# A change to a kernel

A Trainium2 kernel in raw Bass. Each change is traced through the code before it is run; then its result is given, and at the end why.

## The inputs

The reference program's inputs, by name, type and shape:

~~~text
x: float32 [4, 256, 256]
ctx_2048: float32 [4, 1601, 256]
pos_BxS2: int32 [4, 1601]
itok_BxS_4096_4607: int32 [4, 256]
mask_BxS2_bk0: bool [4, 1601]
L0_attn_qn_g: float32 [256]
L0_attn_qn_b: float32 [256]
L0_attn_kvn_g: float32 [256]
L0_attn_kvn_b: float32 [256]
L0_attn_Wq: float32 [256, 256]
L0_attn_bq: float32 [256]
L0_attn_Wkv: float32 [256, 512]
L0_attn_bkv: float32 [512]
L0_attn_Wo: float32 [256, 256]
L0_attn_bo: float32 [256]
L0_attn_ln_g: float32 [16]
L0_attn_ln_b: float32 [16]
L0_ffn_w_fc: float32 [1024, 256]
L0_ffn_w_proj: float32 [256, 1024]
L1_attn_norm_scale: float32 [256]
L1_attn_conv_w: float32 [256, 1, 4]
L1_attn_conv_b: float32 [256]
L1_attn_in_proj_w: float32 [768, 256]
L1_attn_dt_bias: float32 [256]
L1_attn_head_mix: float32 [16, 16]
L1_attn_out_proj_w: float32 [256, 256]
L1_xattn_Wq: float32 [2048, 256]
L1_xattn_Wk: float32 [512, 256]
L1_xattn_Wv: float32 [512, 256]
L1_xattn_Wo: float32 [256, 2048]
L1_xattn_q_norm_w: float32 [128]
L1_xattn_k_norm_w: float32 [128]
L1_ffn_w_gate: float32 [256, 8]
L1_ffn_wi_0: float32 [8, 256, 128]
L1_ffn_wi_1: float32 [8, 256, 128]
L1_ffn_wo: float32 [8, 128, 256]
~~~

## The kernel

This version passes the check below. Parts that the changes do not touch are left out, as marked.

~~~python
import math
from contextlib import ExitStack
import numpy as np
import concourse.bass as bass
from concourse import mybir
ALU = mybir.AluOpType
ACT = mybir.ActivationFunctionType
F32 = mybir.dt.float32
BF16 = mybir.dt.bfloat16
F16 = mybir.dt.float16
I32 = mybir.dt.int32
U32 = mybir.dt.uint32
U8 = mybir.dt.uint8
AX_X = mybir.AxisListType.X
P = 128
BATCH, SEQ, DM = 4, 256, 256
QT = SEQ // P
TILES = BATCH * QT
TOK = BATCH * SEQ
DC = DM // P
CTX = 1601
HEADS = 16
# ... lines 23 to 36 left out
    def sb(self, name, shape, dt=F32):
        return self.ctx.enter_context(self.nc.sbuf_tensor(f"{self.name}_{name}", shape, dt))
    def banks(self):
        return self.ctx.enter_context(self.nc.psum_tensor(f"{self.name}_banks", [P, 8, 512], F32))
    def sem(self, name):
        s = self.ctx.enter_context(self.nc.semaphore(f"{self.name}_{name}"))
        self.numbers.append(s.num)
        return s
    def rewind(self):
        numbers, runs = sorted(self.numbers), []
# ... lines 47 to 51 left out
        for first, end in runs:
# ... lines 53 to 55 left out
    def link(ins):
        done[0] += 1
        ins.then_inc(sem, 1)
        engine.wait_ge(sem, done[0])
# ... lines 60 to 62 left out
        last = nc.vector.bn_stats(stats[:, t, :], x[:, t, :])
    link(last)
    for t in range(TILES):
        last = nc.vector.bn_aggr(mean_var[:, t, :], stats[:, t, :])
    link(last)
def bcast(ap, axis, n):
    shape = list(ap.shape)
    shape.insert(axis, n)
    return ap.unsqueeze(axis).to_broadcast(shape)
def self_attention(nc, x, const, w):
    with Stage(nc, "self") as st:
        sb, sem = st.sb, st.sem
        ps = st.banks()
        PAD = 32
# ... lines 77 to 93 left out
        mean_var = sb("mean_var", [P, TILES, 2])
        rs = sb("rs", [P, 4, TILES])
        size = sb("size", [P, 3, TILES])
        xn = sb("xn", [P, TILES, DM])
# ... lines 98 to 117 left out
        x_loaded, loaded, late_loaded, out_loaded = sem("x_loaded"), sem("weights_loaded"), sem("causal_loaded"), sem("out_weights_loaded")
        bias_added, zeroed, ident_ready = sem("bias_added"), sem("zeroed"), sem("ident_ready")
        dve_step, rs_ready, rs_done = sem("dve_step"), sem("rs_ready"), sem("rs_done")
        size_ready, size_done, turn_ready = sem("size_ready"), sem("size_done"), sem("turn_ready")
        xn_ready, xt_ready, qin_ready, kvin_ready = sem("xn_ready"), sem("xt_ready"), sem("qin_ready"), sem("kvin_ready")
# ... lines 123 to 128 left out
        out_ready, out_taken = sem("out_ready"), sem("out_taken")
        with nc.Block() as block:
# ... lines 131 to 180 left out
            def _(ve):
# ... lines 182 to 205 left out
                def take_qkv(t):
                    ve.wait_ge(qkv_ready, t + 1)
                    nc.vector.tensor_tensor(qk[:, t % 2, :], ps[:, 4 + t % 2, :], b_qk[:], ALU.add)
                    ins = nc.vector.tensor_tensor(v[:, t, :, 0:HD0], ps[:, 6 + t % 2, 0:DM].rearrange("p (h d) -> p h d", h=HEADS),
# ... lines 210 to 326 left out
            def _(pe):
# ... lines 328 to 334 left out
                def project(t):
                    pe.wait_ge(qin_ready, t // QT + 1)
                    pe.wait_ge(kvin_ready, t // QT + 1)
                    if t >= 2:
                        pe.wait_ge(qkv_taken, t - 1)
                    tok = slice(t * P, (t + 1) * P)
                    for dst, src, wt in ((ps[:, 4 + t % 2, 0:DM], qin_t, w_qk[:, :, 0:DM]),
                                         (ps[:, 4 + t % 2, DM:2 * DM], kvin_t, w_qk[:, :, DM:2 * DM]),
                                         (ps[:, 6 + t % 2, 0:DM], kvin_t, w_v)):
                        for c in range(DC):
                            last = nc.tensor.matmul(dst, src[:, c, tok], wt[:, c, :], start=(c == 0), stop=(c == DC - 1))
                    last.then_inc(qkv_ready, 1)
# ... lines 347 to 365 left out
                def score(u):
# ... lines 367 to 369 left out
                    for t in range(QT):
                        for i in range(4):
                            rows = slice(PAD * i, PAD * (i + 1))
# ... lines 373 to 424 left out
def memory_attention(nc, x, const, a):
    with Stage(nc, "memory") as st:
        sb, sem = st.sb, st.sem
        ps = st.banks()
# ... lines 429 to 436 left out
        mean_var = sb("mean_var", [P, TILES, 2])
        rs = sb("rs", [P, 6, TILES])
        half = sb("half", [P, TILES])
        xn = sb("xn", [P, TILES, DM])
# ... lines 441 to 453 left out
        dve_step, rs_ready, rs_done = sem("dve_step"), sem("rs_ready"), sem("rs_done")
        xn_ready, xt_ready, xnt_hi, xnt_lo = sem("xn_ready"), sem("xt_ready"), sem("xnt_hi"), sem("xnt_lo")
# ... lines 456 to 467 left out
        with nc.Block() as block:
# ... lines 469 to 510 left out
            def _(ve):
                link = chain(ve, dve_step)
                row_stats(nc, link, x, stats, mean_var)
                nc.vector.tensor_scalar(rs[:, 0, :], mean_var[:, :, 1], 1e-5, None, ALU.add).then_inc(rs_ready, 1)
                ve.wait_ge(rs_done, 2)
                for t in range(TILES):
                    nc.vector.tensor_scalar(xn[:, t, :], x[:, t, :], mean_var[:, t, 0:1], rs[:, 1, t:t + 1],
                                            ALU.subtract, ALU.mult).then_inc(xn_ready, 1)
                for b in range(BATCH):
                    ve.wait_ge(xnt_hi, b + 1)
                    tok = slice(b * SEQ, (b + 1) * SEQ)
                    nc.vector.tensor_tensor(xn_t[1][:, :, tok], ps[:, 4 + b, :].rearrange("p (c n) -> p c n", c=DC), xn_t[0][:, :, tok],
                                            ALU.subtract).then_inc(xnt_lo, 1)
                ve.wait_ge(turned_loaded[0], 16)
                ve.wait_ge(turned_hi, 1)
                nc.vector.tensor_tensor(ctx_t[1][:, 0], raw_t[:, 0], ctx_t[0][:, 0], ALU.subtract).then_inc(turned_lo, 1)
# ... lines 527 to 535 left out
                def rest(t, g):
                    n = TURNS * t + g
                    part, rows, some = turned_probs(t, g)
                    ve.wait_ge(pt_hi, n + 1)
                    nc.vector.tensor_tensor(p_t[1][rows, n % 2, some, :], part, p_t[0][rows, n % 2, some, :], ALU.subtract).then_inc(pt_lo, 1)
# ... lines 541 to 560 left out
            def _(ac):
# ... lines 562 to 577 left out
                def high(t, g):
                    n = TURNS * t + g
                    part, rows, some = turned_probs(t, g)
# ... lines 581 to 583 left out
                    nc.scalar.copy(p_t[0][rows, n % 2, some, :], part).then_inc(pt_hi, 1)
                turned_high(0)
                for b in range(BATCH):
                    ac.wait_ge(xt_ready, b + 1)
# ... lines 588 to 601 left out
            def _(pe):
                for b in range(BATCH):
                    pe.wait_ge(xn_ready, 2 * b + 2)
# ... lines 605 to 608 left out
                    last.then_inc(xt_ready, 1)
# ... lines 610 to 659 left out
def ternary_ffn(nc, x, const, a):
    with Stage(nc, "ffn") as st:
        sb, sem = st.sb, st.sem
        ps = st.banks()
# ... lines 664 to 675 left out
        mean_var = sb("mean_var", [P, TILES, 2])
        rs = sb("rs", [P, 2, TILES])
        half = sb("half", [P, TILES])
        rows = sb("rows", [P, TILES, DM])
# ... lines 680 to 693 left out
        loaded = [sem("fc_loaded"), sem("proj_loaded")]
        dve_step, rs_ready, rs_done = sem("dve_step"), sem("rs_ready"), sem("rs_done")
        ones_ready, sizes_ready, size_spread, sizes_known = sem("ones_ready"), sem("sizes_ready"), sem("size_spread"), sem("sizes_known")
        fc_ready, proj_ready = sem("fc_ready"), sem("proj_ready")
# ... lines 698 to 702 left out
        with nc.Block() as block:
            @block.sync
            def _(sp):
                sp.dma_start(raw[0][:].rearrange("p (c n) -> p c n", c=DC), a["L0_ffn_w_fc"].rearrange("(c p) n -> p c n", p=P)).then_inc(loaded[0], 16)
                sp.dma_start(raw[1][:].rearrange("p (c n) -> p c n", c=FC), a["L0_ffn_w_proj"].rearrange("(c p) n -> p c n", p=P)).then_inc(loaded[1], 16)
            @block.gpsimd
            def _(gp):
# ... lines 710 to 712 left out
                gp.wait_ge(rs_ready, 1)
                nc.gpsimd.tensor_tensor(rs[:, 1, :], rs[:, 0, :], half[:], ALU.pow).then_inc(rs_done, 1)
# ... lines 715 to 726 left out
            def _(ve):
                link = chain(ve, dve_step)
                row_stats(nc, link, x, stats, mean_var)
                nc.vector.tensor_scalar(rs[:, 0, :], mean_var[:, :, 1], 1.0 + 1e-6, 1e-6 * 1e-5, ALU.mult, ALU.add).then_inc(rs_ready, 1)
                ve.wait_ge(rs_done, 1)
                for s in range(2):
# ... lines 733 to 744 left out
                    nc.vector.tensor_scalar(rows[:, some, :], rows[:, some, :], -CLIP, None, ALU.max).then_inc(rows_ready, 1)
# ... lines 746 to 759 left out
                for b in range(BATCH):
                    ve.wait_ge(hi_ready, b + 1)
                    tok = slice(b * SEQ, (b + 1) * SEQ)
                    nc.vector.tensor_tensor(rows_lo[:, :, tok], ps[:, 4 + b, :].rearrange("p (c n) -> p c n", c=DC),
                                            rows_hi[:, :, tok], ALU.subtract).then_inc(lo_ready, 1)
                ternary(1).then_inc(proj_ready, 1)
# ... lines 766 to 776 left out
                def h_rest(t):
                    ve.wait_ge(hhi_ready, t + 1)
                    nc.vector.tensor_tensor(h_lo[:, t % 2], ps[:, 4:6, :].rearrange("p a (c n) -> p (a c) n", n=P),
                                            h_hi[:, t % 2], ALU.subtract).then_inc(hlo_ready, 1)
# ... lines 781 to 798 left out
            def _(ac):
                for i in range(2):
                    ac.wait_ge(loaded[i], 16)
# ... lines 802 to 807 left out
                def gelu(t):
# ... lines 809 to 812 left out
                    nc.scalar.activation(h[:, t % 2, :], ps[:, 2 * (t % 2):2 * (t % 2) + 2, :].rearrange("p a n -> p (a n)"), ACT.Gelu,
                                         scale=up_size[:, t:t + 1], accum_out=hsum[:, t:t + 1]).then_inc(h_ready, 1)
                def centre(t):
# ... lines 816 to 818 left out
                    nc.scalar.activation(off[:, t % 2, :], h[:, t % 2, :], ACT.Identity, bias=hmean[:, t:t + 1]).then_inc(off_ready, 1)
                def square(t):
                    if t >= 2:
                        ac.wait_ge(squared, t - 1)
                    nc.scalar.activation(squares[:, t % 2, :], h[:, t % 2, :], ACT.Square, bias=hmean[:, t:t + 1],
# ... lines 824 to 840 left out
            def _(pe):
                pe.wait_ge(ones_ready, 1)
                for b in range(BATCH):
                    pe.wait_ge(rows_ready, b // QT + 1)
                    for c in range(DC):
                        for q in range(QT):
                            last = nc.tensor.transpose(ps[:, 4 + b, c * SEQ + q * P:c * SEQ + (q + 1) * P],
                                                       rows[:, b * QT + q, c * P:(c + 1) * P], const["ident"][:])
# ... lines 849 to 852 left out
                def up(t):
                    if t >= 2:
                        pe.wait_ge(h_ready, t - 1)
                    tok = slice(t * P, (t + 1) * P)
                    for n in range(2):
                        for k, (part, c) in enumerate((part, c) for part in (rows_hi, rows_lo) for c in range(DC)):
# ... lines 859 to 869 left out
                def down(t):
# ... lines 871 to 874 left out
                    for k, (part, c) in enumerate((part, c) for part in (h_hi, h_lo) for c in range(FC)):
                        last = nc.tensor.matmul(ps[:, 6 + t % 2, 0:DM], part[:, t % 2, c, :], tern[1][:, c, :],
                                                start=(k == 0), stop=(k == 2 * FC - 1))
                    last.then_inc(down_ready, 1)
                pe.wait_ge(fc_ready, 1)
                pe.wait_ge(lo_ready, 1)
                up(0)
                up(1)
                pe.wait_ge(lo_ready, BATCH)
                for t in range(TILES):
                    if t == 1:
                        pe.wait_ge(proj_ready, 1)
                    if t >= 1:
                        down(t - 1)
                    turn(t)
                    if t + 2 < TILES:
                        up(t + 2)
                down(TILES - 1)
def gated_scan(nc, x, const, a, w):
    with Stage(nc, "scan") as st:
        sb, sem = st.sb, st.sem
        ps = st.banks()
# ... lines 897 to 902 stand in the diff
        mix = sb("mix", [P, DC, HEADS])
        same = sb("same", [P, HEADS])
        mixer = sb("mixer", [P, DC, DM])
        norm_scale, conv_b, dt_bias = sb("norm_scale", [P, DC]), sb("conv_b", [P, DC]), sb("dt_bias", [P, DC])
        conv_w = sb("conv_w", [P, DC, TAPS])
# ... lines 908 to 914 stand in the diff
        conv_in = sb("conv_in", [P, DC, BATCH, TAPS - 1 + SEQ])
        acc = sb("acc", [P, DC, BATCH, SEQ])
        xs = sb("xs", [P, DC, TOK])
        keep_chunk = sb("keep_chunk", [P, TOK])
# ... lines 919 to 947 stand in the diff
                for dst, src in (
                    (norm_scale[:], w["norm_scale"]), (conv_w[:], w["conv_w"]), (conv_b[:], w["conv_b"]), (dt_bias[:], w["dt_bias"]),
                    (w_in[:], w["in_proj_w"].rearrange("(c p) n -> p c n", p=P)),
                    (cos[:], a["c_scan_cos"]), (sin[:], a["c_scan_sin"]), (same[:], a["c_scan_same"]),
                    (mix[:], a["mix_rows"]),
                    (w_out[:], w["out_proj_w"].rearrange("(c p) n -> p c n", p=P)),
                ):
                    sp.dma_start(dst, src).then_inc(loaded, 16)
            @block.gpsimd
            def _(gp):
                nc.gpsimd.memset(half[:], -0.5)
                nc.gpsimd.memset(keep_chunk[:], 1.0)
                nc.gpsimd.memset(keep_row[:], 1.0)
# ... lines 961 to 972 stand in the diff
                    s = w_swap[:, c, :].rearrange("p (h s d) -> p h s d", s=2, d=HEADS // 2)
                    nc.gpsimd.tensor_copy(s[:, :, 0, :], v[:, :, 1, :])
                    last = nc.gpsimd.tensor_copy(s[:, :, 1, :], v[:, :, 0, :])
                last.then_inc(swap_ready, 1)
                for c in range(DC):
# ... lines 978 to 1094 stand in the diff
                    pe.wait_ge(xr_ready, 2 * b + 2)
                    for c in range(DC):
                        for q in range(QT):
# ... lines 1098 to 1136 stand in the diff
KT = QT + CTX_TILES
QCOLS = REP * SEQ
CHUNKS = [(s, min(512, KEYS - s)) for s in range(0, KEYS, 512)]
NCH = len(CHUNKS)
H2 = HD // 2
ROUND = 1.5 * 2.0 ** 23
TWO_PI = (6.28125, 0.0019353071693331003, 1.0253131677018246e-11)
HALVES = 2
HALF = QCOLS // HALVES
STEPS = HALVES * KT
GROUPS = BATCH * KVH
ALL = GROUPS * STEPS
UNITS = QT + NCH
EVERY = STEPS // UNITS
AHEAD = 55
EARLY = 9
PIECES = REP * QT * NCH
def rows_of(tile):
    return P if tile < KT - 1 else CTX_REST
def tiles_of(chunk):
    return range(4 * chunk, min(4 * chunk + 4, KT))
def start_of(u):
    return EVERY * u - AHEAD
# ... lines 1160 to 1187 left out
def ctx_span(chunk):
    first = max(4 * chunk - QT, 0)
    return slice(first * P, min((4 * chunk + 4 - QT) * P, CTX))
def half_tables(engine, tab, gain, cos, sin, s):
    cols, n = slice(s * H2, (s + 1) * H2), cos.shape[1]
    engine.tensor_tensor(tab[0][:, :, cols], cos, bcast(gain[:, 0, cols], 1, n), ALU.mult)
    return engine.tensor_tensor(tab[1][:, :, cols], sin, bcast(gain[:, 1, cols], 1, n), ALU.mult)
def count_turns(link, engine, angle, turns, where_f, where, freq):
    wide = list(angle.shape)
    link(engine.tensor_copy(where_f, where))
    link(engine.tensor_tensor(angle, bcast(where_f, 2, wide[2]), bcast(freq, 1, wide[1]), ALU.mult))
    link(engine.tensor_scalar(turns, angle, 1.0 / (2.0 * math.pi), ROUND, ALU.mult, ALU.add))
    return engine.tensor_scalar(turns, turns, ROUND, None, ALU.subtract)
# ... lines 1201 to 1204 left out
def waves(step, engine, sin, cos, angle, turns, half_pi):
    engine.activation(sin, angle, ACT.Sin)
    step(engine.activation(turns, angle, ACT.Abs))
    return engine.activation(cos, turns, ACT.Sin, scale=-1.0, bias=half_pi)
def cross_attention(nc, x, const, a, w):
    with Stage(nc, "cross") as keep:
        sb = keep.sb
# ... lines 1212 to 1222 left out
        own_t = [sb(f"own_t_{part}", [P, DC, TOK], BF16) for part in ("hi", "lo")]
# ... lines 1224 to 1229 left out
        sin = sb("sin", [P, KT, H2])
        cos = angle
        k_tab = [sb(f"k_tab_{f}", [P, KT, HD]) for f in ("cos", "sin")]
        q_tab = [sb(f"q_tab_{f}", [P, QT, HD]) for f in ("cos", "sin")]
        with Stage(nc, "cross_w") as st:
# ... lines 1235 to 1237 left out
            mean_var = st.sb("mean_var", [P, TILES, 2])
            rs = st.sb("rs", [P, 3, TILES])
            weight_loaded = {n: st.sem(f"w_{n}_loaded") for n in "kvqo"}
            small, dve_step, act_step, rs_ready, rs_done, row_ready = (st.sem(s) for s in ("small", "dve_step", "act_step", "rs_ready", "rs_done", "row_ready"))
# ... lines 1242 to 1244 left out
            loaded, high_done = st.sem("loaded"), st.sem("high_done")
# ... lines 1246 to 1251 left out
            with nc.Block() as block:
                @block.sync
                def _(sp):
                    sp.dma_start(where[:], a["positions"][0]).then_inc(small, 16)
                    sp.dma_start(freq[:], a["c_cross_freq"].partition_broadcast(P)).then_inc(small, 16)
                    for gain, src in ((k_gain, "k_norm_w"), (q_gain, "q_norm_w")):
                        sp.dma_start(gain[:, 0, :], w[src].partition_broadcast(P)).then_inc(loaded, 16)
                        sp.dma_start(gain[:, 1, 0:H2], w[src][H2:HD].partition_broadcast(P)).then_inc(loaded, 16)
                        sp.dma_start(gain[:, 1, H2:HD], w[src][0:H2].partition_broadcast(P)).then_inc(loaded, 16)
                    sp.dma_start(own8[:], a["c_cross_own"]).then_inc(loaded, 16)
# ... lines 1262 to 1277 left out
                def _(ac):
                    step = chain(ac, act_step)
                    ac.wait_ge(rs_ready, 1)
                    nc.scalar.activation(rs[:, 1, :], rs[:, 0, :], ACT.Sqrt).then_inc(rs_done, 1)
                    ac.wait_ge(angle_ready, 1)
                    waves(step, nc.scalar, sin[:], cos[:], angle[:], turns[:], const["half_pi"][:]).then_inc(waves_ready, 1)
# ... lines 1284 to 1308 left out
                def _(ve):
                    link = chain(ve, dve_step)
                    row_stats(nc, link, x, stats, mean_var)
                    nc.vector.tensor_scalar(rs[:, 0, :], mean_var[:, :, 1], 1e-5, None, ALU.add).then_inc(rs_ready, 1)
# ... lines 1313 to 1315 left out
                    ve.wait_ge(loaded, 16 * 7)
# ... lines 1317 to 1321 left out
                    for t in range(TILES):
                        nc.vector.tensor_scalar(row[:, t, :], x[:, t, :], mean_var[:, t, 0:1], rs[:, 2, t:t + 1],
                                                ALU.subtract, ALU.mult).then_inc(row_ready, 1)
# ... lines 1325 to 1342 left out
def cross_stream(nc, x, const, a, w_q, w_kv, w_o, k_gain, q_gain, freq, ones, own, half, own_t, in_t, ctx_t,
                 where, where_f, angle, turns, sin, k_tab, q_tab):
    with Stage(nc, "stream") as st:
        sb, sem = st.sb, st.sem
        ps = st.banks()
        cos = angle
# ... lines 1349 to 1367 left out
        acc = sb("acc", [P, 2, QCOLS])
        inv = sb("inv", [P, REP * QT])
        att = [sb(f"att_{part}", [P, REP, SEQ], BF16) for part in ("hi", "lo")]
        projected, squared, v_taken, taken = sem("projected"), sem("squared"), sem("v_taken"), sem("taken")
# ... lines 1372 to 1376 left out
        att_hi, att_lo, out_ready, added = sem("att_hi"), sem("att_lo"), sem("out_ready"), sem("added")
        ctx_loaded, ctx_hi, ctx_ready = sem("ctx_loaded"), sem("ctx_hi"), sem("ctx_ready")
        where_loaded, pool_step, turns_ready, angle_step, angle_ready = (sem(s) for s in ("where_loaded", "pool_step", "turns_ready", "angle_step", "angle_ready"))
        act_step, waves_ready, q_tab_ready, k_tab_ready = sem("act_step"), sem("waves_ready"), sem("q_tab_ready"), sem("k_tab_ready")
# ... lines 1381 to 1432 left out
        with nc.Block() as block:
# ... lines 1434 to 1443 left out
            def _(pe):
                def matmuls(out, tile, b, moving, terms):
                    order = [(one, two, c) for one, two in ((0, 0), (0, 1), (1, 0)) for c in range(DC)]
                    for n in terms:
                        one, two, c = order[n]
                        if tile < QT:
                            rows = own_t[one][:, c, (QT * b + tile) * P:(QT * b + tile + 1) * P]
                        else:
                            rows = in_t[one][:, c, (tile - QT) * P:(tile - QT + 1) * P]
# ... lines 1453 to 1458 left out
                def project(u, e):
                    g, i, chunk = unit(u)
                    b, k = divmod(g, KVH)
                    if i < QT:
                        if e == 0:
                            wait_part(u, 0)
                        if e < 2:
                            last = matmuls(ps[:, bank_of(u, 0), :], i, b, lambda two, c: w_q[two][:, c, k * 512:(k + 1) * 512],
                                           range(3 * e, 3 * e + 3))
                        if e == 1:
                            last.then_inc(projected, 1)
                        return
                    if e >= width(u):
                        return
                    n, z = divmod(e, 2)
                    if z == 0:
                        wait_part(u, n)
                    if e == 0 and k == 0 and b >= 1:
                        pe.wait_ge(ctx_ready, NCH * (b - 1) + chunk + 1)
                    last = matmuls(ps[:, bank_of(u, n), z * 2 * HD:(z + 1) * 2 * HD], tiles_of(chunk)[e], b,
                                   lambda two, c: w_kv[two][:, c, k].rearrange("p e d -> p (e d)"), range(3 * DC))
                    if z == 1 or e == width(u) - 1:
                        last.then_inc(projected, 1)
# ... lines 1482 to 1500 left out
                def score(step):
# ... lines 1502 to 1506 left out
                    if step >= 2:
                        pe.wait_ge(lowered_ready, step - 1)
# ... lines 1509 to 1808 left out
def expert_ffn(nc, x, const, a, w):
    with Stage(nc, "moe") as st:
        sb, sem = st.sb, st.sem
        ps = st.banks()
        E, M = 8, 128
        PAIRS = [slice(e, e + 2) for e in range(0, E, 2)]
# ... lines 1815 to 1821 left out
        mean_var = sb("mean_var", [P, TILES, 2])
        rs = sb("rs", [P, 6, TILES])
        half = sb("half", [P, TILES])
        xn = sb("xn", [P, TILES, DM])
# ... lines 1826 to 1829 left out
        which = sb("which", [P, TILES, E], U32)
# ... lines 1831 to 1835 left out
        inner = sb("inner", [P, 2, 512])
# ... lines 1837 to 1839 left out
        dve_step, rs_ready, rs_done = sem("dve_step"), sem("rs_ready"), sem("rs_done")
        xn_ready, xt_ready, xnt_ready, xnt_lo = sem("xn_ready"), sem("xt_ready"), sem("xnt_ready"), sem("xnt_lo")
# ... lines 1842 to 1844 left out
        with nc.Block() as block:
# ... lines 1846 to 1855 left out
            def _(gp):
                nc.gpsimd.memset(half[:], -0.5).then_inc(rs_done, 1)
                gp.wait_ge(rs_done, 1)
                def pair_rest(p):
                    pair = PAIRS[p]
# ... lines 1861 to 2015 left out
    w.update(cos=a["c_self_cos"], sin=a["c_self_sin"], causal=a["c_self_causal"], x=a["x"], ident=a["c_ident"])
# ... lines 2017 to 2105 left out
~~~

## The check

Each version is built for the chip and then run in the instruction-level simulator with its race detector on. The run must end, and the outputs must be finite and agree with the reference within bounds. A version can fail by a data race, a semaphore race, a deadlock, NaN or inf, wrong values, a read of memory that it has not written, or a refusal by the build. The simulator fills memory that was never written with NaN and refuses most reads of bytes that still belong to an earlier tile.

## Change 1, to the kernel above

~~~diff
--- before.py
+++ after.py
@@ -897,6 +897,8 @@
         CHUNK, TAPS = 32, 4
         NC = SEQ // CHUNK
         RUNS = BATCH * NC
+        PAIR_ROWS = BATCH // 2
+        PROJECTED = ((0, "dt"), (1, "dt"), (0, "v"), (0, "swap"), (1, "v"), (1, "swap"), (0, "gate"), (1, "gate"))
         w_in = sb("w_in", [P, DC, 3 * DM])
         w_swap = sb("w_swap", [P, DC, DM])
         w_out = sb("w_out", [P, DC, DM])
@@ -908,7 +910,7 @@
         cos, sin = sb("cos", [P, SEQ]), sb("sin", [P, SEQ])
         stats = sb("stats", [P, TILES, 6])
         mean_var = sb("mean_var", [P, TILES, 2])
-        rs = sb("rs", [P, 6, TILES])
+        rs = sb("rs", [P, 4, TILES])
         half = sb("half", [P, TILES])
         xn = sb("xn", [P, TILES, DM])
         xr = sb("xr", [P, TILES, DM])
@@ -919,29 +921,35 @@
         keep_row = sb("keep_row", [P, RUNS])
         dt = sb("dt", [P, DC, TOK])
         v_in = sb("v_in", [P, DC, TOK])
-        v_sin = sb("v_sin", [P, TOK])
-        gate = sb("gate", [P, DC, TOK])
+        v_sin = sb("v_sin", [P, DC, TOK])
         decay = sb("decay", [P, DC, TOK])
         since = sb("since", [P, DC, TOK])
-        grow = sb("grow", [P, TOK])
         local = sb("local", [P, DC, TOK])
-        shrink = sb("shrink", [P, TOK])
-        runs = sb("runs", [P, 8, RUNS])
-        final = sb("final", [P, DC, TOK])
-        y = sb("y", [P, DC, TOK])
+        runs = sb("runs", [P, DC, 8, RUNS])
+        grow = conv_in[:].rearrange("p c b n -> p (c b n)")[:, 0:DC * TOK].rearrange("p (c n) -> p c n", c=DC)
+        shrink, gate = v_sin, dt
+        final = xr[:].rearrange("p t n -> p (t n)").rearrange("p (c n) -> p c n", c=DC)
+        y = acc[:].rearrange("p c b n -> p c (b n)")
         loaded = sem("weights_loaded")
         dve_step, rs_ready, rs_done, masks_ready = sem("dve_step"), sem("rs_ready"), sem("rs_done"), sem("masks_ready")
-        xr_ready, xt_ready, xt_taken, conv_done, xs_ready = sem("xr_ready"), sem("xt_ready"), sem("xt_taken"), sem("conv_done"), sem("xs_ready")
-        swap_ready, proj_ready, dt_in, dt_ln, act_step = sem("swap_ready"), sem("proj_ready"), sem("dt_in"), sem("dt_ln"), sem("act_step")
-        proj_taken, gate_ready = sem("proj_taken"), sem("gate_ready")
+        xr_ready, xt_ready, scaled, conv_done, xs_ready = sem("xr_ready"), sem("xt_ready"), sem("scaled"), sem("conv_done"), sem("xs_ready")
+        swap_ready, proj_ready, dt_in, dt_exp, dt_ln, act_step = sem("swap_ready"), sem("proj_ready"), sem("dt_in"), sem("dt_exp"), sem("dt_ln"), sem("act_step")
+        v_taken, swap_taken, v_turned, gate_ready = sem("v_taken"), sem("swap_taken"), sem("v_turned"), sem("gate_ready")
         since_ready, grow_ready, shrink_ready, runs_ready, runs_exp = sem("since_ready"), sem("grow_ready"), sem("shrink_ready"), sem("runs_ready"), sem("runs_exp")
-        decay_used, decay_exp, final_ready = sem("decay_used"), sem("decay_exp"), sem("final_ready")
-        normed_added = sem("normed_added")
+        decay_exp, seen_ready = sem("decay_exp"), sem("seen_ready")
+        final_sum = [sem(f"final_sum_{c}") for c in range(2)]
+        xn_ready, normed_added = sem("xn_ready"), sem("normed_added")
         mixed, y_ready, out_ready, out_taken = sem("mixed"), sem("y_ready"), sem("out_ready"), sem("out_taken")
         def pair(j):
             return ps[:, 2 * (j % 4):2 * (j % 4) + 2, :].rearrange("p a n -> p (a n)")
+        def projected(c, name):
+            return pair(PROJECTED.index((c, name)))
         def chunks(ap):
             return ap.rearrange("p (k n) -> p k n", n=CHUNK)
+        def first(ap):
+            return ap.rearrange("p (b k) -> p b k", b=BATCH)
+        def by_row(ap):
+            return ap.rearrange("p (b n) -> p b n", b=BATCH)
         with nc.Block() as block:
             @block.sync
             def _(sp):
@@ -961,12 +969,10 @@
                 nc.gpsimd.memset(conv_in[:, :, :, 0:TAPS - 1], 0.0).then_inc(masks_ready, 1)
                 gp.wait_ge(masks_ready, 1)
                 nc.gpsimd.memset(chunks(keep_chunk[:])[:, :, 0:1], 0.0)
-                nc.gpsimd.memset(keep_row[:].rearrange("p (b k) -> p b k", b=BATCH)[:, :, 0:1], 0.0).then_inc(masks_ready, 1)
+                nc.gpsimd.memset(first(keep_row[:])[:, :, 0:1], 0.0).then_inc(masks_ready, 1)
                 for i in range(2):
                     gp.wait_ge(rs_ready, i + 1)
                     nc.gpsimd.tensor_tensor(rs[:, 2 * i + 1, :], rs[:, 2 * i, :], half[:], ALU.pow).then_inc(rs_done, 1)
-                gp.wait_ge(xr_ready, TILES)
-                nc.gpsimd.tensor_tensor(x[:], x[:], xn[:], ALU.add).then_inc(normed_added, 1)
                 gp.wait_ge(loaded, 160)
                 for c in range(DC):
                     v = w_in[:, c, DM:2 * DM].rearrange("p (h s d) -> p h s d", s=2, d=HEADS // 2)
@@ -978,117 +984,150 @@
                     last = nc.gpsimd.tensor_tensor(mixer[:, c, :].rearrange("p (m d) -> p m d", m=HEADS),
                                                    bcast(mix[:, c, :], 2, HEADS), bcast(same[:], 1, HEADS), ALU.mult)
                 last.then_inc(swap_ready, 1)
+                for c in range(DC):
+                    gp.wait_ge(v_taken, c + 1)
+                    gp.wait_ge(swap_taken, c + 1)
+                    nc.gpsimd.tensor_tensor(v_in[:, c, :], v_in[:, c, :], v_sin[:, c, :], ALU.add).then_inc(v_turned, 1)
+                gp.wait_ge(seen_ready, 1)
+                nc.gpsimd.tensor_tensor(final[:, 0, :], final[:, 0, :], local[:, 0, :], ALU.add).then_inc(final_sum[0], 1)
+                gp.wait_ge(xn_ready, TILES)
+                nc.gpsimd.tensor_tensor(x[:], x[:], xn[:], ALU.add).then_inc(normed_added, 1)
             @block.vector
             def _(ve):
                 link = chain(ve, dve_step)
                 row_stats(nc, link, x, stats, mean_var)
-                nc.vector.tensor_scalar(rs[:, 0, :], mean_var[:, :, 1], 1e-5, None, ALU.add).then_inc(rs_ready, 1)
+                nc.vector.tensor_scalar(rs[:, 0, :], mean_var[:, :, 1], 1.0 + 1e-6, 1e-6 * 1e-5, ALU.mult, ALU.add).then_inc(rs_ready, 1)
+                nc.vector.tensor_scalar(rs[:, 2, :], mean_var[:, :, 1], 1e-5, None, ALU.add).then_inc(rs_ready, 1)
                 ve.wait_ge(rs_done, 1)
-                link(nc.vector.tensor_tensor(rs[:, 4, :], rs[:, 1, :], rs[:, 1, :], ALU.mult))
-                link(nc.vector.tensor_tensor(rs[:, 5, :], rs[:, 4, :], mean_var[:, :, 1], ALU.mult))
-                nc.vector.tensor_scalar(rs[:, 2, :], rs[:, 5, :], 1e-6, None, ALU.add).then_inc(rs_ready, 1)
                 for t in range(TILES):
-                    last = nc.vector.tensor_scalar(xn[:, t, :], x[:, t, :], mean_var[:, t, 0:1], rs[:, 1, t:t + 1],
-                                                   ALU.subtract, ALU.mult)
-                link(last)
+                    nc.vector.tensor_scalar(xr[:, t, :], x[:, t, :], mean_var[:, t, 0:1], rs[:, 1, t:t + 1],
+                                            ALU.subtract, ALU.mult).then_inc(xr_ready, 1)
+                ve.wait_ge(loaded, 160)
+                ve.wait_ge(masks_ready, 2)
+                for h in range(2):
+                    rows = slice(PAIR_ROWS * h, PAIR_ROWS * (h + 1))
+                    ve.wait_ge(scaled, PAIR_ROWS * (h + 1))
+                    for c in range(DC):
+                        inner = conv_in[:, c, rows, TAPS - 1:]
+                        last = nc.vector.tensor_scalar(inner, inner, 60000.0, -60000.0, ALU.min, ALU.max)
+                    link(last)
+                    for c in range(DC):
+                        link(nc.vector.tensor_scalar(acc[:, c, rows], conv_in[:, c, rows, 0:SEQ], conv_w[:, c, 0:1], None, ALU.mult))
+                        for k in range(1, TAPS):
+                            ins = nc.vector.scalar_tensor_tensor(acc[:, c, rows], conv_in[:, c, rows, k:k + SEQ], conv_w[:, c, k:k + 1],
+                                                                 acc[:, c, rows], ALU.mult, ALU.add)
+                            if k < TAPS - 1:
+                                link(ins)
+                        ins.then_inc(conv_done, 1)
                 ve.wait_ge(rs_done, 2)
                 for t in range(TILES):
-                    nc.vector.tensor_scalar(xr[:, t, :], xn[:, t, :], rs[:, 3, t:t + 1], None, ALU.mult).then_inc(xr_ready, 1)
-                ve.wait_ge(loaded, 160)
-                ve.wait_ge(masks_ready, 2)
-                for b in range(BATCH):
-                    ve.wait_ge(xt_ready, b + 1)
-                    for c in range(DC):
-                        last = nc.vector.tensor_scalar(conv_in[:, c, b, TAPS - 1:], ps[:, b, c * SEQ:(c + 1) * SEQ],
-                                                       norm_scale[:, c:c + 1], 60000.0, ALU.mult, ALU.min)
-                    last.then_inc(xt_taken, 1)
-                ve.wait_ge(xt_taken, BATCH)
-                link(nc.vector.tensor_scalar(conv_in[:], conv_in[:], -60000.0, None, ALU.max))
-                for c in range(DC):
-                    link(nc.vector.tensor_scalar(acc[:, c], conv_in[:, c, :, 0:SEQ], conv_w[:, c, 0:1], None, ALU.mult))
-                    for k in range(1, TAPS):
-                        ins = nc.vector.scalar_tensor_tensor(acc[:, c], conv_in[:, c, :, k:k + SEQ], conv_w[:, c, k:k + 1], acc[:, c],
-                                                             ALU.mult, ALU.add)
-                        if k < TAPS - 1:
-                            link(ins)
-                    ins.then_inc(conv_done, 1)
-                rows = [P, BATCH, SEQ]
-                for c in range(DC):
-                    ve.wait_ge(proj_ready, 4 * c + 1)
-                    ins = nc.vector.tensor_scalar(dt[:, c, :], pair(4 * c), dt_bias[:, c:c + 1], 20.0, ALU.add, ALU.min)
-                    ins.then_inc(dt_in, 1)
-                    by_row = lambda ap: ap.rearrange("p (b n) -> p b n", b=BATCH)
-                    ve.wait_ge(proj_ready, 4 * c + 2)
-                    nc.vector.tensor_tensor(by_row(v_in[:, c, :]), by_row(pair(4 * c + 1)), bcast(cos[:], 1, BATCH), ALU.mult)
-                    ve.wait_ge(proj_ready, 4 * c + 3)
-                    ins = nc.vector.tensor_tensor(by_row(v_sin[:]), by_row(pair(4 * c + 2)), bcast(sin[:], 1, BATCH), ALU.mult)
-                    ins.then_inc(proj_taken, 1)
-                    ve.wait_ge(proj_taken, c + 1)
-                    link(nc.vector.tensor_tensor(v_in[:, c, :], v_in[:, c, :], v_sin[:], ALU.add))
+                    nc.vector.tensor_scalar(xn[:, t, :], x[:, t, :], mean_var[:, t, 0:1], rs[:, 3, t:t + 1],
+                                            ALU.subtract, ALU.mult).then_inc(xn_ready, 1)
+                def wait_projected(c, name):
+                    ve.wait_ge(proj_ready, PROJECTED.index((c, name)) + 1)
+                def take_dt(c):
+                    wait_projected(c, "dt")
+                    nc.vector.tensor_scalar(dt[:, c, :], projected(c, "dt"), dt_bias[:, c:c + 1], 20.0, ALU.add, ALU.min).then_inc(dt_in, 1)
+                def take_v(c):
+                    wait_projected(c, "v")
+                    nc.vector.tensor_tensor(by_row(v_in[:, c, :]), by_row(projected(c, "v")), bcast(cos[:], 1, BATCH), ALU.mult).then_inc(v_taken, 1)
+                    wait_projected(c, "swap")
+                    nc.vector.tensor_tensor(by_row(v_sin[:, c, :]), by_row(projected(c, "swap")), bcast(sin[:], 1, BATCH),
+                                            ALU.mult).then_inc(swap_taken, 1)
+                def fall(c):
                     ve.wait_ge(dt_ln, c + 1)
                     link(nc.vector.tensor_scalar(dt[:, c, :], dt[:, c, :], 0.001, 2.0, ALU.max, ALU.min))
-                    link(nc.vector.tensor_tensor(v_in[:, c, :], v_in[:, c, :], dt[:, c, :], ALU.mult))
                     link(nc.vector.tensor_tensor_scan(decay[:, c, :], keep_chunk[:], dt[:, c, :], 0.0, ALU.mult, ALU.add))
                     link(nc.vector.tensor_scalar(decay[:, c, :], decay[:, c, :], 20.0, None, ALU.min))
                     nc.vector.tensor_tensor(chunks(since[:, c, :]), chunks(decay[:, c, :]),
                                             chunks(decay[:, c, :])[:, :, 0:1].to_broadcast([P, RUNS, CHUNK]),
                                             ALU.subtract).then_inc(since_ready, 1)
+                    ve.wait_ge(v_turned, c + 1)
+                    link(nc.vector.tensor_tensor(v_in[:, c, :], v_in[:, c, :], dt[:, c, :], ALU.mult))
+                def total_of(c):
+                    total = runs[:, c, 0, :]
+                    link(nc.vector.tensor_copy(runs[:, c, 2, :], chunks(decay[:, c, :])[:, :, CHUNK - 1]))
+                    link(nc.vector.tensor_tensor_scan(total, keep_row[:], runs[:, c, 2, :], 0.0, ALU.mult, ALU.add))
+                    link(nc.vector.tensor_scalar(total, total, 80.0, None, ALU.min))
+                    link(nc.vector.tensor_tensor(first(runs[:, c, 3, :]), first(total), first(total)[:, :, 0:1].to_broadcast([P, BATCH, NC]),
+                                                 ALU.subtract))
+                    nc.vector.memset(runs[:, c, 6, :], 0.0)
+                    nc.vector.tensor_scalar(runs[:, c, 3, :], runs[:, c, 3, :], 20.0, None, ALU.min).then_inc(runs_ready, 1)
+                    ve.wait_ge(runs_ready, c + 1)
+                def sum_up(c):
                     ve.wait_ge(grow_ready, c + 1)
-                    link(nc.vector.tensor_tensor(v_in[:, c, :], v_in[:, c, :], grow[:], ALU.mult))
+                    link(nc.vector.tensor_tensor(v_in[:, c, :], v_in[:, c, :], grow[:, c, :], ALU.mult))
                     link(nc.vector.tensor_tensor_scan(local[:, c, :], keep_chunk[:], v_in[:, c, :], 0.0, ALU.mult, ALU.add))
                     ve.wait_ge(shrink_ready, c + 1)
-                    ins = nc.vector.tensor_tensor(local[:, c, :], local[:, c, :], shrink[:], ALU.mult)
-                    ins.then_inc(decay_used, 1)
-                    ve.wait_ge(decay_used, c + 1)
-                    total, seed = runs[:, 0, :], runs[:, 1, :]
-                    first = lambda ap: ap.rearrange("p (b k) -> p b k", b=BATCH)
-                    link(nc.vector.tensor_copy(runs[:, 2, :], chunks(decay[:, c, :])[:, :, CHUNK - 1]))
-                    link(nc.vector.tensor_tensor_scan(total, keep_row[:], runs[:, 2, :], 0.0, ALU.mult, ALU.add))
-                    link(nc.vector.tensor_scalar(total, total, 80.0, None, ALU.min))
-                    link(nc.vector.tensor_tensor(first(runs[:, 3, :]), first(total), first(total)[:, :, 0:1].to_broadcast([P, BATCH, NC]),
-                                                 ALU.subtract))
-                    nc.vector.tensor_scalar(runs[:, 3, :], runs[:, 3, :], 20.0, None, ALU.min).then_inc(runs_ready, 1)
+                    link(nc.vector.tensor_tensor(local[:, c, :], local[:, c, :], shrink[:, c, :], ALU.mult))
+                def carry(c):
+                    seed = runs[:, c, 1, :]
                     ve.wait_ge(runs_exp, c + 1)
-                    link(nc.vector.tensor_tensor(seed, chunks(local[:, c, :])[:, :, CHUNK - 1], runs[:, 4, :], ALU.mult))
-                    link(nc.vector.memset(runs[:, 6, :], 0.0))
-                    link(nc.vector.tensor_copy(first(runs[:, 6, :])[:, :, 1:NC], first(seed)[:, :, 0:NC - 1]))
-                    link(nc.vector.tensor_tensor_scan(runs[:, 7, :], keep_row[:], runs[:, 6, :], 0.0, ALU.mult, ALU.add))
-                    link(nc.vector.tensor_tensor(runs[:, 7, :], runs[:, 7, :], runs[:, 5, :], ALU.mult))
+                    link(nc.vector.tensor_tensor(seed, chunks(local[:, c, :])[:, :, CHUNK - 1], runs[:, c, 4, :], ALU.mult))
+                    link(nc.vector.tensor_copy(first(runs[:, c, 6, :])[:, :, 1:NC], first(seed)[:, :, 0:NC - 1]))
+                    link(nc.vector.tensor_tensor_scan(runs[:, c, 7, :], keep_row[:], runs[:, c, 6, :], 0.0, ALU.mult, ALU.add))
+                    link(nc.vector.tensor_tensor(runs[:, c, 7, :], runs[:, c, 7, :], runs[:, c, 5, :], ALU.mult))
                     ve.wait_ge(decay_exp, c + 1)
-                    link(nc.vector.tensor_tensor(chunks(final[:, c, :]), chunks(since[:, c, :]), bcast(runs[:, 7, :], 2, CHUNK), ALU.mult))
-                    nc.vector.tensor_tensor(final[:, c, :], final[:, c, :], local[:, c, :], ALU.add).then_inc(final_ready, 1)
+                    return nc.vector.tensor_tensor(chunks(final[:, c, :]), chunks(since[:, c, :]), bcast(runs[:, c, 7, :], 2, CHUNK), ALU.mult)
+                take_dt(0)
+                take_dt(1)
+                take_v(0)
+                fall(0)
+                total_of(0)
+                take_v(1)
+                sum_up(0)
+                fall(1)
+                carry(0).then_inc(seen_ready, 1)
+                total_of(1)
+                sum_up(1)
+                link(carry(1))
+                nc.vector.tensor_tensor(final[:, 1, :], final[:, 1, :], local[:, 1, :], ALU.add).then_inc(final_sum[1], 1)
                 for c in range(DC):
                     ve.wait_ge(mixed, c + 1)
                     ve.wait_ge(gate_ready, c + 1)
-                    nc.vector.tensor_tensor(y[:, c, :], pair(8 + c), gate[:, c, :], ALU.mult).then_inc(y_ready, 1)
+                    nc.vector.tensor_tensor(y[:, c, :], pair(c), gate[:, c, :], ALU.mult).then_inc(y_ready, 1)
                 ve.wait_ge(normed_added, 1)
                 for t in range(TILES):
                     ve.wait_ge(out_ready, t + 1)
                     nc.vector.tensor_tensor(x[:, t, :], x[:, t, :], ps[:, 4 + t % 4, 0:DM], ALU.add).then_inc(out_taken, 1)
             @block.scalar
             def _(ac):
-                for c in range(DC):
-                    ac.wait_ge(conv_done, c + 1)
-                    nc.scalar.activation(xs[:, c, :], acc[:, c].rearrange("p b n -> p (b n)"), ACT.Silu,
-                                         bias=conv_b[:, c:c + 1]).then_inc(xs_ready, 1)
+                ac.wait_ge(loaded, 160)
+                ac.wait_ge(masks_ready, 1)
+                for b in range(BATCH):
+                    ac.wait_ge(xt_ready, b + 1)
+                    for c in range(DC):
+                        last = nc.scalar.activation(conv_in[:, c, b, TAPS - 1:], ps[:, b, c * SEQ:(c + 1) * SEQ], ACT.Identity,
+                                                    scale=norm_scale[:, c:c + 1])
+                    last.then_inc(scaled, 1)
+                for h in range(2):
+                    for c in range(DC):
+                        rows = slice(PAIR_ROWS * h, PAIR_ROWS * (h + 1))
+                        ac.wait_ge(conv_done, DC * h + c + 1)
+                        nc.scalar.activation(xs[:, c, h * 512:(h + 1) * 512], acc[:, c, rows].rearrange("p b n -> p (b n)"), ACT.Silu,
+                                             bias=conv_b[:, c:c + 1]).then_inc(xs_ready, 1)
                 step = chain(ac, act_step)
                 for c in range(DC):
                     ac.wait_ge(dt_in, c + 1)
-                    step(nc.scalar.activation(dt[:, c, :], dt[:, c, :], ACT.Exp))
+                    nc.scalar.activation(dt[:, c, :], dt[:, c, :], ACT.Exp).then_inc(dt_exp, 1)
+                for c in range(DC):
+                    ac.wait_ge(dt_exp, c + 1)
                     nc.scalar.activation(dt[:, c, :], dt[:, c, :], ACT.Ln, bias=1.0).then_inc(dt_ln, 1)
+                for c in range(DC):
                     ac.wait_ge(since_ready, c + 1)
-                    if c >= 1:
-                        ac.wait_ge(decay_used, c)
-                    nc.scalar.activation(grow[:], since[:, c, :], ACT.Exp).then_inc(grow_ready, 1)
-                    ins = nc.scalar.activation(shrink[:], since[:, c, :], ACT.Exp, scale=-1.0)
-                    ins.then_inc(shrink_ready, 1)
+                    ac.wait_ge(conv_done, 2 * DC)
+                    nc.scalar.activation(grow[:, c, :], since[:, c, :], ACT.Exp).then_inc(grow_ready, 1)
+                    ac.wait_ge(v_turned, c + 1)
+                    nc.scalar.activation(shrink[:, c, :], since[:, c, :], ACT.Exp, scale=-1.0).then_inc(shrink_ready, 1)
                     ac.wait_ge(shrink_ready, c + 1)
                     nc.scalar.activation(since[:, c, :], decay[:, c, :], ACT.Exp, scale=-1.0).then_inc(decay_exp, 1)
                     ac.wait_ge(runs_ready, c + 1)
-                    nc.scalar.activation(runs[:, 4, :], runs[:, 3, :], ACT.Exp)
-                    nc.scalar.activation(runs[:, 5, :], runs[:, 3, :], ACT.Exp, scale=-1.0).then_inc(runs_exp, 1)
-                    ac.wait_ge(proj_ready, 4 * c + 4)
-                    nc.scalar.activation(gate[:, c, :], pair(4 * c + 3), ACT.Sigmoid).then_inc(gate_ready, 1)
+                    nc.scalar.activation(runs[:, c, 4, :], runs[:, c, 3, :], ACT.Exp)
+                    nc.scalar.activation(runs[:, c, 5, :], runs[:, c, 3, :], ACT.Exp, scale=-1.0).then_inc(runs_exp, 1)
+                for c in range(DC):
+                    ac.wait_ge(proj_ready, PROJECTED.index((c, "gate")) + 1)
+                    ac.wait_ge(grow_ready, c + 1)
+                    nc.scalar.activation(gate[:, c, :], projected(c, "gate"), ACT.Sigmoid).then_inc(gate_ready, 1)
             @block.tensor
             def _(pe):
                 for b in range(BATCH):
@@ -1098,39 +1137,48 @@
                             last = nc.tensor.transpose(ps[:, b, c * SEQ + q * P:c * SEQ + (q + 1) * P],
                                                        xr[:, b * QT + q, c * P:(c + 1) * P], const["ident"][:])
                     last.then_inc(xt_ready, 1)
+                def project(j, n):
+                    c, name = PROJECTED[j]
+                    wt, col = {"dt": (w_in, 0), "v": (w_in, DM), "swap": (w_swap, 0), "gate": (w_in, 2 * DM)}[name]
+                    for d in range(DC):
+                        last = nc.tensor.matmul(ps[:, 2 * (j % 4) + n, :], wt[:, d, col + c * P:col + (c + 1) * P],
+                                                xs[:, d, n * 512:(n + 1) * 512], start=(d == 0), stop=(d == DC - 1))
+                    return last
                 pe.wait_ge(xs_ready, DC)
-                pe.wait_ge(swap_ready, 1)
-                for c in range(DC):
-                    for k, (wt, col) in enumerate(((w_in, 0), (w_in, DM), (w_swap, 0), (w_in, 2 * DM))):
-                        if c == 1:
-                            if k == 0:
-                                pe.wait_ge(dt_in, 1)
-                            elif k < 3:
-                                pe.wait_ge(proj_taken, 1)
-                            else:
-                                pe.wait_ge(gate_ready, 1)
+                for j in range(4):
+                    if PROJECTED[j][1] == "swap":
+                        pe.wait_ge(swap_ready, 1)
+                    project(j, 0)
+                pe.wait_ge(xs_ready, 2 * DC)
+                for j in range(4):
+                    project(j, 1).then_inc(proj_ready, 1)
+                for j, (freed, count) in zip(range(4, 8), ((dt_in, 1), (dt_in, 2), (v_taken, 1), (swap_taken, 1))):
+                    pe.wait_ge(freed, count)
+                    project(j, 0)
+                    project(j, 1).then_inc(proj_ready, 1)
+                pe.wait_ge(swap_ready, 2)
+                pe.wait_ge(v_taken, 2)
+                pe.wait_ge(swap_taken, 2)
+                for d in range(DC):
+                    pe.wait_ge(final_sum[d], 1)
+                    for c in range(DC):
                         for n in range(2):
-                            for d in range(DC):
-                                last = nc.tensor.matmul(ps[:, 2 * k + n, :], wt[:, d, col + c * P:col + (c + 1) * P],
-                                                        xs[:, d, n * 512:(n + 1) * 512], start=(d == 0), stop=(d == DC - 1))
-                        last.then_inc(proj_ready, 1)
-                pe.wait_ge(final_ready, DC)
-                pe.wait_ge(swap_ready, 2)
-                pe.wait_ge(gate_ready, DC)
-                for c in range(DC):
-                    for n in range(2):
-                        for d in range(DC):
                             last = nc.tensor.matmul(ps[:, 2 * c + n, :], mixer[:, d, c * P:(c + 1) * P],
                                                     final[:, d, n * 512:(n + 1) * 512], start=(d == 0), stop=(d == DC - 1))
-                    last.then_inc(mixed, 1)
-                pe.wait_ge(y_ready, DC)
-                for t in range(TILES):
-                    if t >= 4:
-                        pe.wait_ge(out_taken, t - 3)
+                        if d == DC - 1:
+                            last.then_inc(mixed, 1)
+                pe.wait_ge(gate_ready, DC)
+                for s in range(2):
                     for d in range(DC):
-                        last = nc.tensor.matmul(ps[:, 4 + t % 4, 0:DM], y[:, d, t * P:(t + 1) * P], w_out[:, d, :],
-                                                start=(d == 0), stop=(d == DC - 1))
-                    last.then_inc(out_ready, 1)
+                        if s == 0:
+                            pe.wait_ge(y_ready, d + 1)
+                        for t in range(4 * s, 4 * s + 4):
+                            if s == 1 and d == 0:
+                                pe.wait_ge(out_taken, t - 3)
+                            last = nc.tensor.matmul(ps[:, 4 + t % 4, 0:DM], y[:, d, t * P:(t + 1) * P], w_out[:, d, :],
+                                                    start=(d == 0), stop=(d == DC - 1))
+                            if d == DC - 1:
+                                last.then_inc(out_ready, 1)
 QH, KVH, HD = 16, 4, 128
 REP = QH // KVH
 KEYS = SEQ + CTX
~~~

### Trace

1. Hunks in order.
 - Constants: `PAIR_ROWS` = 2 and `PROJECTED`, eight (c, name) entries.
 - Buffers: `rs` shrinks to 4 slots, `v_sin` gains a c axis, and `runs` becomes [P, DC, 8, RUNS]. `grow` lies over `conv_in`, `shrink` is `v_sin`, `gate` is `dt`, `final` lies over `xr`, and `y` lies over `acc`.
 - Semaphores: `xt_taken`, `proj_taken`, `decay_used` and `final_ready` go. `scaled`, `dt_exp`, `v_taken`, `swap_taken`, `v_turned`, `seen_ready`, `final_sum[0..1]` and `xn_ready` come.
 - Pool: the x+xn add moves last, with the v_in+v_sin adds and the `final[:, 0]` add before it.
 - Vector: new rs formulas, convolution in two halves, split projection helpers.
 - Scalar: PSUM evacuation with `norm_scale`, halved Silu, new order of the exponentials.
 - Tensor: `project(j, n)`, mixing with d outermost, output in two groups of four.

2. rs algebra. The old product is (var+e)^-½ · (var/(var+e)+1e-6)^-½ with e = 1e-5, so the inverse square is var + 1e-6·var + 1e-11. The new `rs[:, 0, :]` is var·(1+1e-6) + 1e-6·1e-5, which is identical. `rs[:, 2, :]` = var+1e-5 feeds `xn`. Slots 0 to 3 fit. Pool waits `rs_ready, i + 1`, with both increments from Vector in queue order. The values agree.

3. Does anything read x after Pool overwrites it? The xr and xn passes read x on Vector. Pool waits `gp.wait_ge(xn_ready, TILES)`, which is 8, then adds. Vector waits `normed_added` before the final x updates.

4. Scalar evacuation. For b=0..3 it waits `xt_ready, b + 1`, reads bank b and writes `conv_in[:, c, b, TAPS - 1:]`; the c=1 instruction increments `scaled`. Scalar is strict FIFO, so that covers c=0. `loaded` is ten DMAs, 160, and is waited for before `norm_scale` is used. SBUF output from fp32 PSUM with a [P,1] scale is legal. The min and max clips follow on Vector, giving the same result as scale, min, max.

5. Convolution. For h=0, `scaled` ≥ 2 and rows 0..1 are used while Scalar may still write rows 2..3: different bytes for either c. Both clips are followed by `link(last)`. Taps 0, 1, 2 are linked and tap 3 increments `conv_done`. h=0 gives 1, 2 and h=1 gives 3, 4; Scalar waits `DC * h + c + 1`, matching. Pads are zeroed before `masks_ready` 2. The Silu slice of two rows × 256 = 512 columns lands at `h * 512`, in the old token order.

6. Do the first projections overwrite banks still being evacuated? `project(j, 0)` for j=0..3 writes banks 0, 2, 4, 6 after `xs_ready` ≥ 2. Banks 0..3 held transposes, and bank 2 is read for b=2, which h=0 on Vector does not wait for. However, every evacuation precedes the first Silu on Scalar's FIFO, so `xs_ready` implies all four. Then `xs_ready` ≥ 4 guards columns 512 on, in banks 1, 3, 5, 7. j=3 waits `swap_ready` 1.

7. Bank reuse, j=4..7. j=4 uses banks 0,1, formerly (0,dt), with `dt_in` 1. j=5 uses banks 2,3, (1,dt), with `dt_in` 2. j=6 uses 4,5, (0,v), with `v_taken` 1. j=7 uses 6,7, (0,swap), with `swap_taken` 1. `proj_ready` reaches j+1 after project(j,1). Each `PROJECTED.index + 1` equals that count: dt 1,2; v 3,5; swap 4,6; gate 7,8.

8. `v_sin` as `shrink`. Vector writes v_sin[c] and raises `swap_taken`; Pool reads it and raises `v_turned`. Scalar writes shrink[c] after `ac.wait_ge(v_turned, c + 1)`. Vector's `v_in *= dt` also waits `v_turned, c + 1`. Ordered for both c.

9. `grow` over `conv_in`. Size: 2·4·259 = 2072 ≥ 2048 elements. Scalar waits `conv_done, 2 * DC`, so the last tap of (h=1, c=1) and everything before it on Vector is finished. The pad memset precedes it through `masks_ready`.

10. `gate` over `dt` looks thin: the lines by it are `proj_ready` 7 and `grow_ready, c + 1`, the latter Scalar's own increment. Vector reads dt[c] in `v_in *= dt` after raising `since_ready`, so `grow_ready` does not cover that read. Scalar, though, has already passed `ac.wait_ge(runs_ready, c + 1)` with c=1. `runs_ready` 2 comes from total_of(1), which Vector issues after fall(1), whose multiply is linked; fall(0) is earlier still. Both reads of dt are complete before either Sigmoid. It holds through `runs_ready`.

11. `final` over `xr`. PE's transposes finish before `xt_ready` 4, then `scaled` 4, then Vector's h=1. The first write of final is in carry(0), later on Vector. `y` over `acc`: the Silu reads end by `xs_ready` 4, project(0,1) follows, and `proj_ready` 1 is waited for by Vector long before y.

12. Exponent chain, c=0. Exp waits `dt_in` 1, and Ln waits `dt_exp` 1. fall(0) waits `dt_ln` 1; clamp, scan and min are linked. Scalar then does grow, then shrink, waits `shrink_ready` 1 and overwrites since[0] with exp(-decay[0]). All readers of the old since are Scalar's own. `decay` is linked before `since_ready`. For c=1 the halves are separate, so no reuse wait is missed in place of `decay_used`.

13. runs slots. The memset of slot 6 sits before the `runs_ready` increment, and `ve.wait_ge(runs_ready, c + 1)` follows, so the copy in carry is ordered. Element k=0 of each row stays 0.0. Slots 4 and 5 are written by Scalar, and `runs_exp` is on the later. Slots 0, 2, 3, 1, 7 are written, linked and then read, each in its own c.

14. carry(0) returns its multiply with `seen_ready`. Pool adds local[0], linked in sum_up(0), and raises `final_sum[0]`. Vector does not touch final[0] again. carry(1) is linked, then the add raises `final_sum[1]`. Pool operands are all SBUF.

15. Cycle hunt. Vector order: dt0, dt1, v0, fall0, total0, v1, sum0, fall1, carry0, total1, sum1, carry1. v1 needs j=4,5, which need only `dt_in` 1, 2. fall1 needs `v_turned` 2, where Pool needs only v1's increments. sum0 needs grow0 and shrink0, ready after fall0. carry0 needs `runs_exp` 1, ready after total0. Scalar c=1 needs fall1 and total1. No wait points forward.

16. Mixing. Banks 0..3 start after `v_taken` 2 and `swap_taken` 2, so (1,v) and (1,swap) have been read. With d outermost four groups are open, one per bank, so no `first_mm` clears another's bits. The PSUM page of the Trainium skill limits that hazard to one bank × quadrant. `mixed` counts c at d=1, and Vector reads `pair(c)`, banks 2c and 2c+1. `mixer` is covered by `swap_ready` 2.

17. Output. Banks 4..7 held the gates; `gate_ready` 2 frees them. s=0: d=0 starts t=0..3 after `y_ready` 1, and d=1 closes them after `y_ready` 2, `out_ready` 1..4. s=1: t=4 waits `out_taken` 1, and t=7 waits 4. Each group again has its own bank.

18. Space falls: gate, grow, shrink, final and y lose their own buffers, while v_sin adds 4 KiB and runs 1 KiB. The semaphores grow by five in a stage of roughly 35.

19. Weighing: the riskiest new access is Scalar's Sigmoid writing `gate` over `dt` while Vector may still multiply by dt. It is closed by `ac.wait_ge(runs_ready, c + 1)` at c=1, behind the linked multiply. Next is PE's early write of bank 2, closed by Scalar's FIFO before `xs_ready`. No fault was found, so the forecast is a pass.

Verdict before the run: it passes the check (chance of passing: 90 in 100).

### Result

The version passed the check. It also gave the right result on a Trainium2 chip.

## Why change 1 passed

A near version failed with a semaphore race:

~~~text
SemaphoreRace: DVE (I-3883) increments semaphore 226:scan_final_ready from 1 to 2 and is not ordered after PE (I-4030)'s wait for it >= 1, which can be met by Pool (I-3707) (incremented it to 1) and also by this update: on hardware the wait may pass after either.
~~~

From that version to this one:

~~~diff
--- before.py
+++ after.py
@@ -937,5 +937,6 @@
         v_taken, swap_taken, v_turned, gate_ready = sem("v_taken"), sem("swap_taken"), sem("v_turned"), sem("gate_ready")
         since_ready, grow_ready, shrink_ready, runs_ready, runs_exp = sem("since_ready"), sem("grow_ready"), sem("shrink_ready"), sem("runs_ready"), sem("runs_exp")
-        decay_exp, seen_ready, final_ready = sem("decay_exp"), sem("seen_ready"), sem("final_ready")
+        decay_exp, seen_ready = sem("decay_exp"), sem("seen_ready")
+        final_sum = [sem(f"final_sum_{c}") for c in range(2)]
         xn_ready, normed_added = sem("xn_ready"), sem("normed_added")
         mixed, y_ready, out_ready, out_taken = sem("mixed"), sem("y_ready"), sem("out_ready"), sem("out_taken")
@@ -989,5 +990,5 @@
                     nc.gpsimd.tensor_tensor(v_in[:, c, :], v_in[:, c, :], v_sin[:, c, :], ALU.add).then_inc(v_turned, 1)
                 gp.wait_ge(seen_ready, 1)
-                nc.gpsimd.tensor_tensor(final[:, 0, :], final[:, 0, :], local[:, 0, :], ALU.add).then_inc(final_ready, 1)
+                nc.gpsimd.tensor_tensor(final[:, 0, :], final[:, 0, :], local[:, 0, :], ALU.add).then_inc(final_sum[0], 1)
                 gp.wait_ge(xn_ready, TILES)
                 nc.gpsimd.tensor_tensor(x[:], x[:], xn[:], ALU.add).then_inc(normed_added, 1)
@@ -1081,5 +1082,5 @@
                 sum_up(1)
                 link(carry(1))
-                nc.vector.tensor_tensor(final[:, 1, :], final[:, 1, :], local[:, 1, :], ALU.add).then_inc(final_ready, 1)
+                nc.vector.tensor_tensor(final[:, 1, :], final[:, 1, :], local[:, 1, :], ALU.add).then_inc(final_sum[1], 1)
                 for c in range(DC):
                     ve.wait_ge(mixed, c + 1)
@@ -1160,5 +1161,5 @@
                 pe.wait_ge(swap_taken, 2)
                 for d in range(DC):
-                    pe.wait_ge(final_ready, d + 1)
+                    pe.wait_ge(final_sum[d], 1)
                     for c in range(DC):
                         for n in range(2):
~~~

The easiest place to break is the hand-off of `final` to the mixing matmuls. Its two halves come from different engines: Pool adds `local` into `final[:, 0, :]`, Vector into `final[:, 1, :]`. PE starts d=0 before d=1 is ready. Nothing orders the two adds: Vector raises `seen_ready` and goes on through `total_of(1)`, `sum_up(1)` and `carry(1)` without waiting for Pool's add.

The near version counted both on one `final_ready`, with `pe.wait_ge(final_ready, d + 1)`. At d=0 the wait for 1 could be met by either increment. The message names this: DVE's increment from 1 to 2 is not ordered after PE's wait for >= 1, which Pool's increment or DVE's can meet. Had DVE's come first, PE could have read `final[:, 0, :]` before Pool's sum. That order on a chip is not run.

Here `final_sum[0]` has only Pool's increment and `final_sum[1]` only Vector's, and PE uses `pe.wait_ge(final_sum[d], 1)`. The deciding rule: an increment that a wait does not count, but that can meet it in place of one that it counts, must be ordered after that wait or after the increments that it counts. The old kernel had both adds on Vector, each incrementing `final_ready`, and PE waited once for `pe.wait_ge(final_ready, DC)`, which needed both increments.

The trace in hindsight. The forecast was right. Step 14 traced both producers and their separate increments, but neither it nor step 16 asked whether one wait could be met by either engine, the risk that the near version's run shows; step 19 ranked two others instead.

A false step: step 13, "Slots 0, 2, 3, 1, 7 are written, linked and then read". The last write of slot 3, the min with 20.0, is not linked; it carries `.then_inc(runs_ready, 1)`, and Scalar's `ac.wait_ge(runs_ready, c + 1)` orders the read.

The recount gives 9 semaphores added, 4 removed and 35 in the stage. The simulator pass shows no race reported on the `gate`, `grow` and `final` overlays; the chip run gave the right result.

To carry over. When work feeding one consumer is split between two engines and the consumer starts on part of it, check that each partial wait can be met only by the engine that wrote that part, with a semaphore for each producer, or with the later increment ordered after the earlier one or after the wait.
